# A change to a kernel

A Trainium2 kernel in raw Bass. Each change is traced through the code before it is run; then its result is given, and at the end why.

## The inputs

The reference program's inputs, by name, type and shape:

~~~text
x: float32 [16, 128, 512]
ctx_2048: float32 [16, 128, 512]
L0_attn_gamma: float32 [512]
L0_attn_Wq: float32 [512, 2048]
L0_attn_Wkv: float32 [512, 256]
L0_attn_Wo: float32 [2048, 512]
L0_xattn_w_in: float32 [384, 128]
L0_xattn_b_in: float32 [384]
L0_xattn_w_out: float32 [128, 128]
L0_xattn_b_out: float32 [128]
L0_xattn_w_ct: float32 [128, 128]
L0_xattn_b_ct: float32 [128]
L0_ffn_gate_w: float32 [2816, 512]
L0_ffn_down_w: float32 [512, 1408]
L0_ffn_gate_norm_w: float32 [512]
L0_ffn_down_norm_w: float32 [1408]
~~~

## The kernel

This version passes the check below. Parts that the changes do not touch are left out, as marked.

~~~python
import numpy as np
from contextlib import ExitStack
import concourse.bass as bass
from concourse import mybir
F32 = mybir.dt.float32
F32R = mybir.dt.float32r
BF16 = mybir.dt.bfloat16
ALU = mybir.AluOpType
ACT = mybir.ActivationFunctionType
AX = mybir.AxisListType
P = 128
B = 16
D = 512
KD = D // P
EPS = 1e-5
BIG = 1e30
H = 16
DH = 128
# ... lines 19 to 22 left out
F = 1408
KF = F // P
# ... lines 25 to 29 left out
def norm_scales(nc, t, again, ctx):
# ... lines 31 to 33 left out
    mean, var = t["mv"][:, :, 0], t["mv"][:, :, 1]
# ... lines 35 to 64 left out
def setup_attention(nc, t, dram):
    with ExitStack() as ctx:
        def sem(name):
            return ctx.enter_context(nc.semaphore(name))
# ... lines 69 to 80 left out
        norm_gpsimd, norm_vector = norm_scales(nc, t, True, ctx)
        block = ctx.enter_context(nc.Block())
        names = ("ident", "cos", "sinS")
        @block.sync
        def _(sp):
            for i in range(4):
                b = i * QUARTER
                sp.dma_start(t["X"][:, b:b + QUARTER, :], dram["x"][b:b + QUARTER].rearrange("b t d -> t b d")).then_inc(x_in[i], 16)
            for k in range(1, KD, 2):
                sp.dma_start(stage[:, k * NQ:(k + 1) * NQ], dram["Wq"][k * P:(k + 1) * P, :]).then_inc(wq_in[k], 16)
        @block.gpsimd
        def _(pool):
            with nc.allow_non_contiguous_dma(reason="512 numbers, once"):
                pool.dma_start(t["gamma"][:, :], dram["gamma"].rearrange("(k p) -> p k", p=P)).then_inc(gamma_in, 16)
            pool.dma_start(wkv[:, :, :], dram["Wkv"].rearrange("(k p) n -> p k n", p=P)).then_inc(wkv_in, 16)
            for k in range(0, KD, 2):
                pool.dma_start(stage[:, k * NQ:(k + 1) * NQ], dram["Wq"][k * P:(k + 1) * P, :]).then_inc(wq_in[k], 16)
            for name in names:
                pool.dma_start(t[name][:, :], dram[name]).then_inc(consts_in, 16)
            pool.dma_start(causal[:, :], dram["causal"]).then_inc(consts_in, 16)
            pool.memset(t["half"][:, :], -0.5).then_inc(const_set, 1)
            pool.memset(t["Dg"][:, :].bitcast(F32), 0.0).then_inc(const_set, 1)
            pool.wait_ge(const_set, 2)
            norm_gpsimd(pool)
        @block.scalar
        def _(act):
            act.wait_ge(gamma_in, 16)
            act.wait_ge(wkv_in, 16)
            for k in range(KD):
                act.activation(t["WkvH"][:, k, :], wkv[:, k, :], ACT.Copy, scale=t["gamma"][:, k:k + 1]).then_inc(hi_done, 1)
            for k in range(KD):
                act.wait_ge(wq_in[k], 16)
                act.activation(t["WqH"][:, k, :], stage[:, k * NQ:(k + 1) * NQ], ACT.Copy,
                               scale=t["gamma"][:, k:k + 1]).then_inc(hi_done, 1)
            act.wait_ge(consts_in, (len(names) + 1) * 16)
            act.activation(t["ident_b"][:, :], t["ident"][:, :], ACT.Copy)
            act.activation(t["causal"][:, :], causal[:, :], ACT.Copy)
            act.dma_start(t["Wo"][:, :, :], dram["Wo"].rearrange("(h p) n -> p h n", p=P)).then_inc(t["wo_in"], 16)
        @block.vector
        def _(dve):
            dve.memset(t["ones"][:, :], 1.0).then_inc(t["ones_set"], 1)
            dve.wait_ge(t["ones_set"], 1)
            dve.tensor_copy(t["onesR"][:, :], t["ones"][:, :])
            dve.wait_ge(gamma_in, 16)
            dve.wait_ge(wkv_in, 16)
            for k in range(KD):
                dve.wait_ge(hi_done, k + 1)
                dve.scalar_tensor_tensor(out=t["WkvL"][:, k, :], in0=wkv[:, k, :], scalar=t["gamma"][:, k:k + 1],
                                         in1=t["WkvH"][:, k, :].bitcast(F32), op0=ALU.mult, op1=ALU.subtract)
            for b in range(B):
                dve.wait_ge(x_in[b // QUARTER], 16)
                dve.bn_stats(t["stats"][:, b, :], t["X"][:, b, :]).then_inc(stats_done, 1)
            dve.wait_ge(stats_done, B)
            def low_parts(first):
                for k in (first, first + 1):
                    dve.wait_ge(wq_in[k], 16)
                    dve.wait_ge(hi_done, KD + k + 1)
                    dve.scalar_tensor_tensor(out=t["WqL"][:, k, :], in0=stage[:, k * NQ:(k + 1) * NQ],
                                             scalar=t["gamma"][:, k:k + 1], in1=t["WqH"][:, k, :].bitcast(F32),
                                             op0=ALU.mult, op1=ALU.subtract)
            norm_vector(dve, (lambda: low_parts(0), lambda: low_parts(2)))
def attention(nc, t):
    STEPS = U * NG
    TK = NG * P
    PAIRS = H // 2
# ... lines 146 to 149 left out
    with ExitStack() as ctx:
        def sb(name, shape, dt):
            return ctx.enter_context(nc.sbuf_tensor(f"a_{name}", shape, dt))
        def sem(name):
            return ctx.enter_context(nc.semaphore(f"a_{name}"))
        def bank(name):
            return ctx.enter_context(nc.psum_tensor(name, [P, 512], F32))
# ... lines 157 to 191 left out
        block = ctx.enter_context(nc.Block())
        def real(g):
            return not isinstance(g, int) or 0 <= g < G
# ... lines 195 to 224 left out
        def _(pe):
# ... lines 226 to 318 left out
        def _(act):
# ... lines 320 to 356 left out
        def _(pool):
            pool.sem_inc(dg_ready, DG0)
            pool.sem_inc(ql_ready, QL0)
            def rotated_low(g, par, r):
                pool.wait_ge(qh_ready, done(g, ROTS, r))
                pool.tensor_tensor(rot_dst(False, True, par, r), rbuf(par, r)[:, 0:rot_width(r)],
                                   rot_dst(True, False, par, r).bitcast(F32), ALU.subtract).then_inc(ql_ready, 1)
            def step(g, par, s):
                pg, ps = before(g, s, 1)
                if real(pg):
                    pool.wait_ge(ph_ready, done(pg, STEPS, ps))
                    pool.tensor_tensor(pl[:, :], pr[:, :], ph[:, :].bitcast(F32), ALU.subtract).then_inc(pl_ready, 1)
                if real(g):
                    pool.wait_ge(negm_ready, done(g, STEPS, s))
                    pool.wait_ge(s_shifted, free(g, STEPS, s))
                    pool.tensor_tensor(
                        Dg[0:32, :].rearrange("p (c i) -> p c i", i=32),
                        t["ident"][0:32, None, 0:32].to_broadcast([32, 16, 32]),
                        negm[:, :, None].to_broadcast([32, 16, 32]), ALU.mult).then_inc(dg_ready, 1)
                if s == STEPS - 2 and real(g + 1):
                    rotated_low(g + 1, 1 - par, 0)
                for pair_g, pair_par, m in pairs_at(g, par, s):
                    rotated_low(pair_g, pair_par, 1 + m)
            groups(pool, step)
        @block.vector
        def _(dve):
# ... lines 383 to 386 left out
            def rotate(g, par, r):
                n = KV + r
                width = rot_width(r)
# ... lines 390 to 395 left out
                def product(dst, lo, hi, to, table, signal=rot_parts):
                    dve.tensor_tensor(dst[to:to + hi - lo, 0:width].rearrange("p (j c) -> p j c", c=P),
                                      bank[lo:hi, 0:width].rearrange("p (j c) -> p j c", c=P),
                                      t[table][lo:hi, None, :].to_broadcast([hi - lo, tokens, P]),
                                      ALU.mult).then_inc(signal, 1)
# ... lines 401 to 407 left out
                dve.tensor_tensor(out, out, turned[:, 0:width], ALU.add).then_inc(rot_ready, 1)
# ... lines 409 to 419 left out
            def normalise(g, s):
                dve.wait_ge(rl_ready, done(g, STEPS, s, RL0))
                dve.wait_ge(y_full, free(g, STEPS, s))
                dve.tensor_tensor(oN[:, s % 2, :], Ob[:, :], rl[:, :], ALU.mult).then_inc(oN_ready, 1)
            def add_to_x(g, s):
# ... lines 425 to 428 left out
                dve.tensor_tensor(xb, xb, Yb[s % 2][:, :], ALU.add).then_inc(x_new, 1)
# ... lines 430 to 433 left out
            def step(g, par, s):
# ... lines 435 to 460 left out
                if s == STEPS - 4 and real(g + 1):
                    for j in range(NG):
                        b = (g + 1) * NG + j
                        row = t["X"][:, bass.ds(b, 1), :].rearrange("p a d -> p (a d)")
                        dve.tensor_scalar(xh[:, j, :], row, t["scale"][:, bass.ds(b, 1)], t["shift"][:, bass.ds(b, 1)],
                                          ALU.mult, ALU.add).then_inc(xh_ready, 1)
            groups(dve, step)
XH = 8
XD = P // XH
BAND = 64
TS = 64
NT = D // TS
PAIRS = XH // 2
WIN = 3 * TS
SLOTS = 8
Q_PARTS = (0, 1, 2, 0, 1, 0)
K_PARTS = (0, 0, 0, 1, 1, 2)
ROWS = len(Q_PARTS) * XD
# ... lines 479 to 485 stand in the diff
    return max(0, (tile - 1) * TS), min(D, (tile + 2) * TS)
def slot_of(p, hh):
    return p // 2 * 4 + hh * 2 + p % 2
def setup_cross(nc, t, dram):
    with ExitStack() as ctx:
        w_in = ctx.enter_context(nc.semaphore("w_in"))
        folded = ctx.enter_context(nc.semaphore("folded"))
        norm_gpsimd, norm_vector = norm_scales(nc, t, False, ctx)
        bv_out = ctx.enter_context(nc.psum_tensor("bv_out", [P, 512], F32))
        block = ctx.enter_context(nc.Block())
        band = ctx.enter_context(nc.sbuf_tensor("band_f32", [P, 3 * 4 * TS], F32))
        band_in = ctx.enter_context(nc.semaphore("band_in"))
        names = ("wqk", "bqk", "wv", "bv", "wout", "bout", "wct", "bct", "live")
        @block.scalar
        def _(act):
            act.dma_start(band[:, :], dram["band"]).then_inc(band_in, 16)
            act.wait_ge(band_in, 16)
            act.activation(t["band"][:, :], band[:, :], ACT.Copy)
        @block.sync
        def _(sp):
# ... lines 506 to 513 stand in the diff
            pe.matmul(bv_out[:, 0:1], t["wout"][:, :], t["bv"][:, :], start=True, stop=True).then_inc(folded, 1)
        @block.gpsimd
        def _(pool):
            norm_gpsimd(pool)
        @block.vector
        def _(dve):
# ... lines 520 to 527 stand in the diff
def real(b):
    return not isinstance(b, int) or 0 <= b < B
def cross(nc, t, dram):
    with ExitStack() as ctx:
        def sb(name, shape, dt):
            return ctx.enter_context(nc.sbuf_tensor(f"x_{name}", shape, dt))
        def sem(name):
            return ctx.enter_context(nc.semaphore(f"x_{name}"))
        Sm = ctx.enter_context(nc.psum_tensor("Sm", [P, 2, 512], F32))
        Se = ctx.enter_context(nc.psum_tensor("Se", [P, 2, 512], F32))
        XY = ctx.enter_context(nc.psum_tensor("XY", [P, 2, 512], F32))
        Ab = ctx.enter_context(nc.psum_tensor("Ab", [P, 512], F32))
        Bb = ctx.enter_context(nc.psum_tensor("Bb", [P, 512], F32))
        x1 = [sb(f"x1{i}", [P, D], F32) for i in range(2)]
        Q, K, Vw, mx = t["Q"], t["K"], t["Vw"], t["mx"]
        qp, kp = sb("qp", [P, 3, D], BF16), sb("kp", [P, 3, D], BF16)
        qr, kr = sb("qr", [P, D], F32), sb("kr", [P, D], F32)
        mr = [sb(f"mr{i}", [32, TS], F32) for i in range(2)]
        m3 = [sb(f"m3{i}", [32, 3, TS], BF16) for i in range(2)]
# ... lines 547 to 552 stand in the diff
                 "k": nc.dram_tensor("k_parts", (3, P, D), BF16, kind="Internal").ap()}
        x1_ready = sem("x1_ready")
        q_full, k_full, v_full, t_full = sem("q_full"), sem("k_full"), sem("v_full"), sem("t_full")
        out_full, wct_full, pv_full = sem("out_full"), sem("wct_full"), sem("pv_full")
        q_high, q_rest, q_mid, q_low = sem("q_high"), sem("q_rest"), sem("q_mid"), sem("q_low")
        k_high, k_rest, k_mid, k_low = sem("k_high"), sem("k_rest"), sem("k_mid"), sem("k_low")
        q_kept, k_kept, q_in, k_in = sem("q_kept"), sem("k_kept"), sem("q_in"), sem("k_in")
        m_high, m_rest, m_mid, m_low = sem("m_high"), sem("m_rest"), sem("m_mid"), sem("m_low")
        m_in = [sem(f"m_in{i}") for i in range(2)]
        sm_full, mx_ready, se_full, ex_ready = sem("sm_full"), sem("mx_ready"), sem("se_full"), sem("ex_ready")
        v_ready, o_ready, sums_ready = sem("v_ready"), sem("o_ready"), sem("sums_ready")
# ... lines 564 to 570 stand in the diff
            if count > 0:
                eng.wait_ge(signal, count)
        def steps(step):
            for b in range(-3, B + 3):
                step(b)
        @block.tensor
        def _(pe):
            def unit(S, rows, s, still, moving):
                p, hf = divmod(s, 2)
                for j in range(2):
                    first = 4 * hf + 2 * j
                    kind = {0: 0, NT - 2: 2}.get(first, 1)
                    masks = t["band"][:, kind * 4 * TS:(kind + 1) * 4 * TS].rearrange("p (a r c) -> p a r c", a=2, r=2)
                    for hh in range(2):
                        at = S[TS * hh:TS * hh + TS, j, 0:2 * WIN].rearrange("p (a w c) -> p a w c", a=2, w=3)[:, :, 0:3:2, :]
                        pe.matmul(at, t["ident_b"][:, TS * hh:TS * hh + TS], masks, start=True, stop=True, skip_group_check=True)
                for j in range(2):
                    for a in range(2):
                        tile = 4 * hf + 2 * j + a
                        lo, hi = window(tile)
                        col = a * WIN + lo - (tile - 1) * TS
                        for hh in range(2):
                            h = slot_of(p, hh)
                            mm = pe.matmul(S[TS * hh:TS * hh + TS, j, col:col + hi - lo],
                                           still[0:rows, h, tile * TS:(tile + 1) * TS], moving[0:rows, h, lo:hi],
                                           start=False, stop=True, skip_group_check=True)
                return mm
            def maximum_scores(b, s):
                if s == 0:
                    wait(pe, q_in, Q_IN * (b + 1))
                    wait(pe, k_in, K_IN * (b + 1))
                wait(pe, mx_ready, SLOTS * b + s)
                unit(Sm, ROWS, s, Q[b % 3], K[b % 3]).then_inc(sm_full, 1)
# ... lines 604 to 609 stand in the diff
                wait(pe, mx_ready, SLOTS * b + 4 * half + 4)
                pe.matmul(Bb[0:32, 0:TS], mx[:, half, 16:48], t["ident"][:, 0:TS], start=True, stop=False)
                pe.matmul(Bb[0:32, 0:TS], mx[:, half, 0:32], t["ident"][:, TS:P], start=False, stop=True).then_inc(t_full, 1)
# ... lines 613 to 616 left out
            def values(b, tiles):
                if tiles[0] == 0:
                    wait(pe, v_ready, b + 1)
                    wait(pe, q_rest, min(b + 4, B))
                    wait(pe, k_rest, min(b + 4, B))
# ... lines 622 to 624 left out
                for tile in tiles:
                    lo, hi = window(tile)
                    at = tile * WIN + lo - (tile - 1) * TS
# ... lines 628 to 634 left out
            def step(b):
                for s in range(SLOTS):
# ... lines 637 to 649 left out
                    if s == 2 and real(b - 2):
                        wait(pe, m_rest, min(2 * b + 2, 2 * B))
# ... lines 652 to 654 left out
                    if s == 3 and real(b + 1):
                        wait(pe, x1_ready, b + 2)
                        wait(pe, x_new, b - 2)
                        for c in range(KD):
                            mm = pe.matmul(Ab[:, c * P:(c + 1) * P], x1[(b + 1) % 2][:, c * P:(c + 1) * P], t["wv"][:, :],
                                           start=True, stop=True)
                        mm.then_inc(v_full, 1)
                    if s == 5 and real(b + 3):
                        wait(pe, o_ready, b)
# ... lines 664 to 669 stand in the diff
                        wait(pe, y_ready, b - 1)
                        pe.matmul(Ab[:, :], t["wct"][:, :], gate[:, :], start=True, stop=True).then_inc(wct_full, 1)
            steps(step)
        @block.scalar
        def _(act):
            act.preload_act_table_set("natural_log_exp_and_others")
            def exponentials(b, s):
                p, hf = divmod(s, 2)
# ... lines 678 to 682 left out
            def maxima_high(b, half):
                wait(act, t_full, 2 * b + half + 1)
                wait(act, m_in[half], M_IN * b)
                act.activation(m3[half][:, 0, :], Bb[0:32, 0:TS], ACT.Copy).then_inc(m_high, 1)
            def high(dst, half, b, full, kept, ready):
                wait(act, full, b + 1)
                wait(act, kept, 16 * b)
                act.activation(dst[:, 0, :], XY[:, half, :], ACT.Identity, bias=t["bqk"][:, half:half + 1]).then_inc(ready, 1)
            def middle(dst, rest, b, rest_ready, ready):
                wait(act, rest_ready, b + 1)
                act.activation(dst[:, 1, :], rest[:, :], ACT.Copy).then_inc(ready, 1)
            def step(b):
                for s in range(SLOTS):
                    if s == 1 and real(b):
                        maxima_high(b, 1)
                    if s == 3 and real(b - 1):
                        wait(act, pv_full, b)
                        wait(act, oN_ready, b - 1)
                        act.activation(oU[:, :, :], XY[:, :, :], ACT.Copy).then_inc(o_ready, 1)
                    if s == 4 and real(b - 2):
                        wait(act, out_full, b - 1)
                        wait(act, wct_full, b - 2)
                        act.activation(gate[:, :], Bb[:, :], ACT.Relu, bias=t["bo"][:, 0:1]).then_inc(gate_ready, 1)
# ... lines 706 to 714 left out
                    if s == 0 and real(b + 2):
                        middle(kp, kr, b + 2, k_rest, k_mid)
                    if s == 4 and real(b - 1):
                        wait(act, sums_ready, b)
                        act.activation(rl[:, :, :], rl[:, :, :], ACT.Ln).then_inc(ln_ready, 1)
                    if s == 5 and real(b - 1):
                        wait(act, ln_ready, b)
# ... lines 722 to 735 stand in the diff
            def maxima_low(b, half):
                n = 2 * b + half
                wait(pool, m_rest, n + 1)
                pool.tensor_tensor(m3[half][:, 1, :], mr[half][:, :], t["ones"][0:32, 0:TS], ALU.mult).then_inc(m_mid, 1)
                wait(pool, m_mid, n + 1)
                pool.tensor_tensor(m3[half][:, 2, :], mr[half][:, :], m3[half][:, 1, :], ALU.subtract).then_inc(m_low, 1)
            def low(dst, rest, b, mid, ready):
                wait(pool, mid, b + 1)
                pool.tensor_tensor(dst[:, 2, :], rest[:, :], dst[:, 1, :], ALU.subtract).then_inc(ready, 1)
# ... lines 745 to 750 stand in the diff
                    wait(pool, gate_ready, b - 1)
                    wait(pool, ctx_in, 16 * (b - 1))
                    pool.tensor_tensor(gate[:, :], gate[:, :], ctxb[:, :], ALU.mult).then_inc(y_ready, 1)
                if real(b + 1):
                    maxima_low(b + 1, 0)
                if real(b - 1):
                    wait(pool, rl_ready, 2 * b)
                    pool.tensor_tensor(oU[:, :, :], oU[:, :, :], rl[:, :, :], ALU.mult).then_inc(oU_scaled, 1)
                if real(b + 3):
                    low(qp, qr, b + 3, q_mid, q_low)
                if real(b - 1):
                    wait(pool, oU_scaled, b)
                    wait(pool, out_full, b - 1)
                    pool.tensor_tensor(oN[:, :], oU[:, 0, :], oU[:, 1, :], ALU.add).then_inc(oN_ready, 1)
            steps(step)
        @block.sync
        def _(sp):
            def keep(name, src, b, done_sem, read, runs, kept):
                wait(sp, read, runs * b)
                wait(sp, done_sem, b + 1)
                sp.dma_start(parts[name].rearrange("j p t -> p j t"), src[:, :, :]).then_inc(kept, 16)
            def spread(name, tiles, runs, b, kept, landed):
                wait(sp, kept, 16 * (b + 1))
                wait(sp, se_full, SLOTS * (b - 2))
                for to, first, n in runs:
                    sp.dma_start(tiles[b % 3][to * XD:(to + n) * XD, :, :].rearrange("r h t -> r (h t)"),
                                 parts[name][first:first + n].rearrange("j (d h) t -> (j d) (h t)", d=XD)).then_inc(landed, 16)
            def maxima_rows(b, half):
                wait(sp, m_low, 2 * b + half + 1)
# ... lines 780 to 800 stand in the diff
            def normalised(b):
                wait(dve, v_full, b - 1)
                dve.tensor_scalar(x1[b % 2][:, :], t["X"][:, b, :], t["scale"][:, b:b + 1], t["shift"][:, b:b + 1],
                                  ALU.mult, ALU.add).then_inc(x1_ready, 1)
            def rest(src, dst, half, b, high_ready, low_ready, ready):
                wait(dve, high_ready, b + 1)
                wait(dve, low_ready, b)
                dve.scalar_tensor_tensor(out=dst[:, :], in0=XY[:, half, :], scalar=t["bqk"][:, half:half + 1], in1=src[:, 0, :],
                                         op0=ALU.add, op1=ALU.subtract).then_inc(ready, 1)
            def maxima(b, s):
# ... lines 811 to 815 left out
                at = 16 + (p % 2) * NT + 4 * hf
# ... lines 817 to 823 left out
            def head_values(b, hh):
                wait(dve, v_full, b + 1)
                wait(dve, pv_full, b - 1)
                for odd in range(2):
                    dst = Vw[b % 2][TS * hh:TS * hh + TS, odd:NT:2, :].rearrange("p c (q u d) -> p c q u d", q=PAIRS, u=2)[:, :, :, hh, :]
                    src = Ab[TS * odd:TS * odd + TS, :].rearrange("p (c y q d) -> p c y q d", c=KD, y=2, q=PAIRS)[:, :, hh]
# ... lines 830 to 835 stand in the diff
            def step(b):
                if b == -3:
                    normalised(0)
                if b == -2:
                    normalised(1)
                for s in range(SLOTS):
                    if real(b + 1):
                        maxima(b + 1, s)
                    if s == 0:
                        if real(b - 3):
                            wait(dve, wct_full, b - 2)
                            dve.scalar_tensor_tensor(out=t["X"][:, b - 3, :], in0=Ab[:, :], scalar=t["bct"][:, 0:1], in1=t["X"][:, b - 3, :],
                                                     op0=ALU.add, op1=ALU.add).then_inc(x_new, 1)
# ... lines 849 to 861 left out
                        head_values(b + 1, 1)
                        maxima_rest(b + 1, 0)
                    if s == 6 and real(b + 3):
# ... lines 865 to 870 stand in the diff
                            for at in (first, first + 8):
                                if at < B - 2:
                                    statistics(at)
                if b == B + 1:
                    statistics(B - 2)
                if b == B + 2:
                    statistics(B - 1)
            steps(step)
# ... lines 879 to 975 stand in the diff
        def sb(name, shape, dt):
            return ctx.enter_context(nc.sbuf_tensor(f"f_{name}", shape, dt))
        def sem(name):
            return ctx.enter_context(nc.semaphore(f"f_{name}"))
        Gb = [ctx.enter_context(nc.psum_tensor(f"Gb{i}", [P, 512], F32)) for i in range(2)]
        Ub = [ctx.enter_context(nc.psum_tensor(f"Ub{i}", [P, 512], F32)) for i in range(2)]
        T1 = ctx.enter_context(nc.psum_tensor("T1", [P, 1024], BF16))
        T2 = ctx.enter_context(nc.psum_tensor("T2", [P, 2048], BF16))
        Yb = ctx.enter_context(nc.psum_tensor("Yf", [P, 512], F32))
        xn = sb("xn", [P, D], F32)
# ... lines 986 to 1013 left out
        block = ctx.enter_context(nc.Block())
# ... lines 1015 to 1025 left out
        def _(pe):
            def gate_up(b, par, c):
                lo, hi = CHUNKS[c]
# ... lines 1029 to 1065 left out
        def _(act):
            act.preload_act_table(ACT.Silu)
            def silu_chunk(b, par, c):
                lo, hi = CHUNKS[c]
# ... lines 1070 to 1074 left out
            def squares(b, c):
                lo, hi = CHUNKS[c]
# ... lines 1077 to 1081 left out
                act.activation(sq[:, 0:hi - lo], h[:, lo:hi], ACT.Square, accum_out=ss[:, c:c + 1]).then_inc(ss_ready, 1)
            def step(b, par):
# ... lines 1084 to 1089 left out
                if real(b - 1):
                    act.wait_ge(t2_full, done(b - 1, 1, 0))
                    act.activation(hqT[:, :], T2[:, 0:F], ACT.Copy).then_inc(hqT_ready, 1)
# ... lines 1093 to 1106 left out
        def _(pool):
            def step(b, par):
                if real(b):
                    for c, (lo, hi) in enumerate(CHUNKS):
                        pool.wait_ge(h_ready, done(b, NC, c, H0))
                        if c == 0 and later(b):
                            pool.wait_ge(hq_ready, b)
                        pool.tensor_tensor(hg[:, lo:hi], h[:, lo:hi], t["g2"][:, lo:hi], ALU.mult).then_inc(hg_ready, 1)
                    pool.wait_ge(hms_ready, done(b, 1, 0))
                    pool.tensor_tensor(rms[:, :], hms[:, :], t["half"][:, :], ALU.pow).then_inc(rms_ready, 1)
                if real(b + 3):
                    pool.wait_ge(xn_ready, done(b + 3, 1, 0))
                    if later(b + 3):
                        pool.wait_ge(xq_ready, b + 3)
                    pool.tensor_tensor(xg[:, :], xn[:, :], t["g1"][:, :], ALU.mult).then_inc(xg_ready, 1)
                if real(b - 1):
                    pool.wait_ge(ys_ready, done(b - 1, 1, 0))
                    x = t["X"][:, bass.ds(b - 1, 1), :].rearrange("p a d -> p (a d)")
                    pool.tensor_tensor(x, x, ys[:, :], ALU.add).then_inc(x_done, 1)
            sequences(pool, step)
        @block.sync
        def _(sp):
            with sp.Fori(0, B) as b:
                sp.wait_ge(x_done, b + 1)
                sp.dma_start(out[bass.ds(b, 1), :, :].rearrange("a t d -> t (a d)"),
                             t["X"][:, bass.ds(b, 1), :].rearrange("p a d -> p (a d)")).then_inc(out_done, 16)
            sp.wait_ge(out_done, 16 * B)
        @block.vector
        def _(dve):
# ... lines 1136 to 1141 left out
                dve.tensor_scalar(xn[:, :], row("X", b), t["scale"][:, bass.ds(b, 1)], t["shift"][:, bass.ds(b, 1)],
                                  ALU.mult, ALU.add).then_inc(xn_ready, 1)
            def quantise_rows(b, part):
                if part == 0:
                    dve.wait_ge(xg_ready, done(b, 1, 0))
                    dve.tensor_reduce(amax[:, :], xg[:, :], AX.X, ALU.max, apply_absolute_value=True).then_inc(x_chain, 1)
                    dve.wait_ge(x_chain, done(b, 5, 0))
                    dve.tensor_scalar(abound[:, :], amax[:, :], EPS, None, ALU.max).then_inc(x_chain, 1)
                    dve.wait_ge(x_chain, done(b, 5, 1))
                    dve.reciprocal(ainv[:, :], abound[:, :]).then_inc(x_chain, 1)
                elif part == 1:
                    dve.wait_ge(x_chain, done(b, 5, 2))
                    dve.tensor_scalar(ascale[:, :], ainv[:, :], 127.0, None, ALU.mult).then_inc(x_chain, 1)
                elif part == 2:
                    dve.wait_ge(x_chain, done(b, 5, 3))
                    dve.tensor_scalar(xr[:, :], xg[:, :], ascale[:, 0:1], MAGIC, ALU.mult, ALU.add).then_inc(x_chain, 1)
                else:
# ... lines 1159 to 1161 left out
                    dve.tensor_scalar(xq[:, :], xr[:, :], -MAGIC, 127.0, ALU.add, ALU.min).then_inc(xq_ready, 1)
            def row_factor(b, par):
                if not isinstance(b, int) or b >= 2:
                    dve.wait_ge(h_ready, (b - 1) * NC + H0)
                dve.tensor_scalar(f1[:, par:par + 1], abound[:, :], t["wf"][:, 0:1], None, ALU.mult).then_inc(f1_ready, 1)
            def hidden(b, par, c):
                lo, hi = CHUNKS[c]
# ... lines 1169 to 1175 left out
                dve.scalar_tensor_tensor(out=h[:, lo:hi], in0=Ub[i][:, 0:hi - lo], scalar=f1[:, par:par + 1],
                                         in1=silu[i][:, 0:hi - lo], op0=ALU.mult, op1=ALU.mult).then_inc(h_ready, 1)
            HC = 9
            def hidden_maximum(b, c):
                lo, hi = CHUNKS[c]
                dve.wait_ge(hg_ready, done(b, NC, c))
                dve.tensor_reduce(hparts[:, c:c + 1], hg[:, lo:hi], AX.X, ALU.max, apply_absolute_value=True).then_inc(h_chain, 1)
            def sum_squares(b):
                dve.wait_ge(ss_ready, done(b, NC, NC - 1))
                dve.tensor_reduce(hsum[:, :], ss[:, 0:NC], AX.X, ALU.add).then_inc(h_chain, 1)
            def mean_square(b):
                dve.wait_ge(h_chain, done(b, HC, 2))
                dve.tensor_scalar(hms[:, :], hsum[:, :], 1.0 / F, EPS, ALU.mult, ALU.add).then_inc(hms_ready, 1)
            def quantise_hidden(b, par):
                dve.wait_ge(h_chain, done(b, HC, 3))
                dve.tensor_reduce(hmax[:, :], hparts[:, :], AX.X, ALU.max).then_inc(h_chain, 1)
                dve.wait_ge(h_chain, done(b, HC, 4))
                dve.wait_ge(rms_ready, done(b, 1, 0))
                dve.tensor_scalar(hbound[:, :], hmax[:, :], rms[:, 0:1], EPS, ALU.mult, ALU.max).then_inc(h_chain, 1)
                dve.wait_ge(h_chain, done(b, HC, 5))
                dve.reciprocal(hinv[:, :], hbound[:, :]).then_inc(h_chain, 1)
                if not isinstance(b, int) or b >= 2:
                    dve.wait_ge(ys_ready, b - 1)
                dve.tensor_scalar(f2[:, par:par + 1], hbound[:, :], t["wf"][:, 1:2], None, ALU.mult).then_inc(f2_ready, 1)
                dve.wait_ge(h_chain, done(b, HC, 6))
                dve.tensor_scalar(hscale[:, :], hinv[:, :], rms[:, 0:1], 127.0, ALU.mult, ALU.mult).then_inc(h_chain, 1)
                dve.wait_ge(h_chain, done(b, HC, 7))
                dve.tensor_scalar(hr[:, :], hg[:, :], hscale[:, 0:1], MAGIC, ALU.mult, ALU.add).then_inc(h_chain, 1)
# ... lines 1204 to 1206 left out
                dve.tensor_scalar(hq[:, :], hr[:, :], -MAGIC, 127.0, ALU.add, ALU.min).then_inc(hq_ready, 1)
# ... lines 1208 to 1236 left out
def program(nc, dram, out):
    with ExitStack() as ctx:
        def sb(name, shape, dt):
            return ctx.enter_context(nc.sbuf_tensor(name, shape, dt))
        t = {
            "X": sb("X", [P, B, D], F32),
            "ident": sb("ident", [P, P], F32), "ident_b": sb("ident_b", [P, P], BF16),
            "ones": sb("ones", [P, P], F32),
# ... lines 1245 to 1247 left out
        t["wo_in"] = ctx.enter_context(nc.semaphore("wo_in"))
        t["ones_set"] = ctx.enter_context(nc.semaphore("ones_set"))
        for name in ("ve", "r1", "r2", "r3", "scale", "shift"):
            t[name] = sb(name, [P, B], F32)
        with ExitStack() as own:
            def sa(name, shape, dt):
                t[name] = own.enter_context(nc.sbuf_tensor(name, shape, dt))
            sa("cos", [P, P], F32)
            sa("onesR", [P, P], F32R)
            sa("Dg", [P, 512], F32R)
            sa("sinS", [P, P], F32)
            sa("causal", [P, P], BF16)
            sa("gamma", [P, KD], F32)
            sa("WqH", [P, KD, NQ], F32R)
            sa("WqL", [P, KD, NQ], F32R)
            sa("WkvH", [P, KD, 2 * DH], F32R)
            sa("WkvL", [P, KD, 2 * DH], F32R)
# ... lines 1265 to 1275 stand in the diff
            sa("band", [P, 3 * 4 * TS], BF16)
            sa("wqk", [P, 2 * P], F32)
            sa("bqk", [P, 2], F32)
            sa("wv", [P, P], F32)
            sa("bv", [P, 1], F32)
            sa("wout", [P, P], F32)
            sa("live", [P, 2], F32)
            sa("mx", [P, 2, 48], F32)
            sa("bout", [P, 1], F32)
# ... lines 1285 to 1291 stand in the diff
            setup_cross(nc, t, dram)
            cross(nc, t, dram)
# ... lines 1294 to 1304 stand in the diff
    inv = (1.0 / 10000.0 ** (np.arange(0, DH, 2, dtype=np.float32) / np.float32(DH))).astype(np.float32)
    angle = np.arange(P, dtype=np.float32)[None, :] * inv[:, None]
    cos, sin = np.cos(angle), np.sin(angle)
# ... lines 1308 to 1318 left out
def cross_layout(w_in, b_in, w_out, b_out, w_ct, b_ct):
    cols = (np.arange(XD)[:, None] + np.arange(XH)[None, :] * XD).reshape(-1)
    cols = np.concatenate([cols, P + cols])
    w_in, w_out = np.asarray(w_in), np.asarray(w_out)
# ... lines 1323 to 1336 left out
def kernel(**inputs):
# ... lines 1338 to 1344 left out
    dram = {name[3:]: nc.dram_tensor(name, a.shape, mybir.dt.from_np(a.dtype), kind="ExternalInput").ap()
# ... lines 1346 to 1350 left out
~~~

## The check

Each version is built for the chip and then run in the instruction-level simulator with its race detector on. The run must end, and the outputs must be finite and agree with the reference within bounds. A version can fail by a data race, a semaphore race, a deadlock, NaN or inf, wrong values, a read of memory that it has not written, or a refusal by the build. The simulator fills memory that was never written with NaN and refuses most reads of bytes that still belong to an earlier tile.

## Change 1, to the kernel above

~~~diff
--- before.py
+++ after.py
@@ -479,7 +479,11 @@
 SHIFTED = ROWS + 3
 Q_RUNS = ((0, 0, 3), (3, 0, 2), (5, 0, 1))
 K_RUNS = ((0, 0, 1), (1, 0, 1), (2, 0, 2), (4, 1, 2))
-GATE_PIECES = 8
+PIECES = [(0, i * F, (i + 1) * F) for i in range(2 * KD)] + [(1, a * D, min(a + 3, KF) * D) for a in range(0, KF, 3)]
+WIDEST = max(hi - lo for _, lo, hi in PIECES)
+GATES = 2 * KD
+SUM_STEP, QUANT_STEP = 0, 6
+MAGIC = 1.5 * 2.0 ** 23
 RING = 6
 VALUE_TILES = ((0, 1, 2), (3, 4, 5), (6, 7))
 def window(tile):
@@ -506,8 +510,6 @@
             for name in names:
                 sp.dma_start(t[name][:, :], dram[name]).then_inc(w_in, 16)
             sp.wait_ge(w_in, 16 * len(names))
-            sp.dma_start(t["gate_f32"][:, :].rearrange("p (k n) -> p k n", k=KD),
-                         dram["gateT"].rearrange("(k p) n -> p k n", p=P)).then_inc(t["gate_in"], 16)
         @block.tensor
         def _(pe):
             pe.wait_ge(w_in, 16 * len(names))
@@ -520,8 +522,6 @@
             norm_vector(dve, (lambda: dve.memset(t["Vw"][1][:, :, :], 1.0),))
             dve.memset(t["Vw"][0][:, :, :], 1.0)
             dve.memset(t["mx"][:, :, :], 0.0)
-            for k in t["K"]:
-                dve.memset(k[ROWS:SHIFTED, :, :], 1.0)
             dve.wait_ge(w_in, 16 * len(names))
             dve.wait_ge(folded, 1)
             dve.tensor_tensor(t["bo"][:, :], bv_out[:, 0:1], t["bout"][:, :], ALU.add)
@@ -547,6 +547,9 @@
         ex = sb("ex", [P, RING, NT * WIN], F32)
         oU, rl = sb("oU", [P, 2, D], F32), sb("rl", [P, 2, D], F32)
         oN = sb("oN", [P, D], F32)
+        w_stage = [sb(f"w_stage{i}", [P, WIDEST], F32) for i in range(2)]
+        w_part = sb("w_part", [P, len(PIECES)], F32)
+        w_size, w_mean, w_inv = sb("w_size", [P, 2], F32), sb("w_mean", [P, 2], F32), sb("w_inv", [P, 2], F32)
         gate = sb("gate", [P, D], F32)
         ctxb = sb("ctxb", [P, D], F32)
         parts = {"q": nc.dram_tensor("q_parts", (3, P, D), BF16, kind="Internal").ap(),
@@ -564,7 +567,15 @@
         ln_ready, rl_ready = sem("ln_ready"), sem("rl_ready")
         oU_scaled, oN_ready = sem("oU_scaled"), sem("oN_ready")
         gate_ready, ctx_in, y_ready, x_new = sem("gate_ready"), sem("ctx_in"), sem("y_ready"), sem("x_new")
+        w_in = [sem(f"w_in{i}") for i in range(2)]
+        w_summed, w_sized, w_total, w_chain = sem("w_summed"), sem("w_sized"), sem("w_total"), sem("w_chain")
+        w_rounded, w_whole, k_ones = sem("w_rounded"), sem("w_whole"), sem("k_ones")
         block = ctx.enter_context(nc.Block())
+        def summed_at(b):
+            return [n for n in (2 * (b - SUM_STEP), 2 * (b - SUM_STEP) + 1) if 0 <= n < len(PIECES)]
+        def quantised_at(b):
+            return [n for n in (2 * (b - QUANT_STEP), 2 * (b - QUANT_STEP) + 1) if 0 <= n < len(PIECES)]
+        TOTALS = {SUM_STEP + GATES // 2: 0, SUM_STEP + len(PIECES) // 2: 1}
         Q_IN, K_IN = 16 * len(Q_RUNS), 16 * len(K_RUNS)
         M_IN = 16 * 3
         def wait(eng, signal, count):
@@ -604,6 +615,8 @@
             def shifted_scores(b, s):
                 if s % 4 == 0:
                     wait(pe, m_in[s // 4], M_IN * (b + 1))
+                if (b, s) == (0, 0):
+                    wait(pe, k_ones, len(K))
                 wait(pe, ex_ready, SLOTS * b + s)
                 unit(Se, SHIFTED, s, K[b % 3], Q[b % 3]).then_inc(se_full, 1)
             def maxima_turned(b, half):
@@ -664,6 +677,13 @@
                         project(b + 3, 0).then_inc(q_full, 1)
                     if s == 6 and real(b + 3):
                         project(b + 3, 1).then_inc(k_full, 1)
+                    if s == 6 and b in TOTALS:
+                        i = TOTALS[b]
+                        wait(pe, v_ready, b + 2)
+                        wait(pe, w_sized, i + 1)
+                        pe.matmul(Ab[:, 0:1], t["ones"][:, :], w_size[:, i:i + 1], start=True, stop=True).then_inc(w_total, 1)
+                    if s == 7 and b in TOTALS:
+                        wait(pe, w_chain, 2 * TOTALS[b] + 1)
                     if s == 7 and real(b - 2):
                         wait(pe, v_ready, min(b + 2, B))
                         wait(pe, x_new, b - 2)
@@ -722,14 +742,19 @@
                         for hh in range(2):
                             act.activation(rl[:, hh, :], rl[:, hh, :], ACT.Exp, scale=-1.0,
                                            bias=t["live"][:, hh:hh + 1]).then_inc(rl_ready, 1)
-                    if b == B - 1:
-                        if s == 0:
-                            act.wait_ge(t["gate_in"], 16)
-                        else:
-                            act.wait_ge(t["gate_sized"], s)
-                        n = KD * 2 * F // GATE_PIECES
-                        act.activation(t["junk"][:, :], t["gate_f32"][:, s * n:(s + 1) * n], ACT.Abs,
-                                       accum_out=t["gate_part"][:, s:s + 1]).then_inc(t["gate_sized"], 1)
+                    for n in summed_at(b):
+                        if s == 1 + n % 2:
+                            i, lo, hi = PIECES[n]
+                            wait(act, w_in[n % 2], 16 * (n // 2 + 1))
+                            wait(act, w_summed, n)
+                            act.activation(w_stage[n % 2][:, 0:hi - lo], w_stage[n % 2][:, 0:hi - lo], ACT.Abs,
+                                           accum_out=w_part[:, n:n + 1]).then_inc(w_summed, 1)
+                    for n in quantised_at(b):
+                        if s == 1 + n % 2:
+                            i, lo, hi = PIECES[n]
+                            wait(act, w_rounded, n + 1)
+                            act.activation((t["gateQ"], t["downQ"])[i][:, lo:hi], w_stage[n % 2][:, 0:hi - lo], ACT.Copy,
+                                           bias=-MAGIC).then_inc(w_whole, 1)
             steps(step)
         @block.gpsimd
         def _(pool):
@@ -745,6 +770,12 @@
             def step(b):
                 if real(b + 2):
                     low(kp, kr, b + 2, k_mid, k_low)
+                if b == -1:
+                    wait(pool, k_low, b + 3)
+                    for i in range(len(K)):
+                        wait(pool, k_ones, i)
+                        pool.memset(K[i][ROWS:SHIFTED, :, :], 1.0).then_inc(k_ones, 1)
+                    wait(pool, k_ones, len(K))
                 if real(b):
                     maxima_low(b, 1)
                 if real(b - 2):
@@ -780,21 +811,37 @@
                 for k in range(3):
                     to = bass.AP(Q[b % 3], (ROWS + k) * XH * D + half * 4 * D, [[XH * D, 1], [TS, 32], [1, TS]])
                     sp.dma_start(to, m3[half][:, k, :]).then_inc(m_in[half], 16)
+            def load(n):
+                i, lo, hi = PIECES[n]
+                if i == 0:
+                    k, at = divmod(lo, 2 * F)
+                    src = dram["gateT"][k * P:(k + 1) * P, at:at + hi - lo]
+                    sp.dma_start(w_stage[n % 2][:, 0:hi - lo], src).then_inc(w_in[n % 2], 16)
+                else:
+                    src = dram["downT"][lo // D * P:hi // D * P, :].rearrange("(k p) n -> p k n", p=P)
+                    sp.dma_start(w_stage[n % 2][:, 0:hi - lo].rearrange("p (k n) -> p k n", n=D), src).then_inc(w_in[n % 2], 16)
             def step(b):
-                if real(b + 2):
-                    keep("k", kp, b + 2, k_low, k_in, K_IN, k_kept)
-                if real(b):
-                    maxima_rows(b, 1)
                 if real(b - 2):
                     wait(sp, y_ready, b - 2)
                     sp.dma_start(ctxb[:, :], dram["ctx"][b - 2]).then_inc(ctx_in, 16)
                 if real(b + 2):
                     spread("q", Q, Q_RUNS, b + 2, q_kept, q_in)
+                    keep("k", kp, b + 2, k_low, k_in, K_IN, k_kept)
+                if real(b):
+                    maxima_rows(b, 1)
+                if real(b + 2):
                     spread("k", K, K_RUNS, b + 2, k_kept, k_in)
                 if real(b + 1):
                     maxima_rows(b + 1, 0)
                 if real(b + 3):
                     keep("q", qp, b + 3, q_low, q_in, Q_IN, q_kept)
+                for n in summed_at(b + 1):
+                    wait(sp, w_summed, n - 1)
+                    load(n)
+                for n in quantised_at(b + 1):
+                    wait(sp, w_summed, len(PIECES))
+                    wait(sp, w_whole, n - 1)
+                    load(n)
             steps(step)
         @block.vector
         def _(dve):
@@ -830,6 +877,29 @@
                     ins = dve.tensor_copy(dst, src)
                 if hh == 1:
                     ins.then_inc(v_ready, 1)
+            def factors(i):
+                n = (GATES, len(PIECES))[i]
+                width = (KD * 2 * F, KF * D)[i]
+                wait(dve, w_total, i + 1)
+                dve.tensor_scalar(w_mean[:, i:i + 1], Ab[:, 0:1], 1.0 / (P * width), EPS, ALU.mult, ALU.max).then_inc(w_chain, 1)
+                wait(dve, w_chain, 2 * i + 1)
+                dve.reciprocal(w_inv[:, i:i + 1], w_mean[:, i:i + 1]).then_inc(w_chain, 1)
+                dve.tensor_scalar(t["wf"][:, i:i + 1], w_mean[:, i:i + 1], 1.0 / 127.0, None, ALU.mult)
+                wait(dve, w_chain, 2 * i + 2)
+            def size(i):
+                first, last = ((0, GATES), (GATES, len(PIECES)))[i]
+                wait(dve, w_summed, last)
+                dve.tensor_reduce(w_size[:, i:i + 1], w_part[:, first:last], AX.X, ALU.add).then_inc(w_sized, 1)
+            def offset(n):
+                i, lo, hi = PIECES[n]
+                piece = w_stage[n % 2][:, 0:hi - lo]
+                wait(dve, w_in[n % 2], 16 * ((len(PIECES) + n) // 2 + 1))
+                dve.tensor_scalar(piece, piece, w_inv[:, i:i + 1], MAGIC, ALU.mult, ALU.add).then_inc(w_rounded, 1)
+            def clip(n):
+                i, lo, hi = PIECES[n]
+                piece = (t["gateQ"], t["downQ"])[i][:, lo:hi]
+                wait(dve, w_whole, n + 1)
+                dve.tensor_scalar(piece, piece, 1.0, -1.0, ALU.min, ALU.max)
             def statistics(b):
                 wait(dve, x_new, b + 1)
                 dve.bn_stats(t["stats"][:, b, :], t["X"][:, b, :])
@@ -865,6 +935,15 @@
                         rest(qp, qr, 0, b + 3, q_high, q_low, q_rest)
                     if s == 7 and real(b + 3):
                         rest(kp, kr, 1, b + 3, k_high, k_low, k_rest)
+                    if s == 3 and b in TOTALS:
+                        size(TOTALS[b])
+                    if s == 6 and b in TOTALS:
+                        factors(TOTALS[b])
+                    for n in quantised_at(b):
+                        if s == n % 2:
+                            offset(n)
+                        if s == 2 + 5 * (n % 2):
+                            clip(n)
                     if b >= B - 1 and s % 2 == 1:
                         first = (b - B + 1) * 4 + s // 2
                         if b < B + 1 and first < B - 2:
@@ -879,97 +958,22 @@
 CHUNKS = [(c, min(F, c + 512)) for c in range(0, F, 512)]
 NC = len(CHUNKS)
 assert NC == 3
-MAGIC = 1.5 * 2.0 ** 23
 def setup_ffn(nc, t, dram):
     with ExitStack() as ctx:
-        def sem(name):
-            return ctx.enter_context(nc.semaphore(name))
-        WIDTHS = (KD * 2 * F, KF * D)
-        PIECE = 2816
-        PIECES = [(i, a) for i, n in enumerate(WIDTHS) for a in range(0, n, PIECE)]
-        GATE = WIDTHS[0] // PIECE
-        w = [t["gate_f32"], ctx.enter_context(nc.sbuf_tensor("down_f32", [P, WIDTHS[1]], F32))]
-        q = (t["gateQ"], t["downQ"])
-        junk = ctx.enter_context(nc.sbuf_tensor("down_junk", [P, PIECE], F32))
-        down_part = ctx.enter_context(nc.sbuf_tensor("down_part", [P, 2], F32))
-        size = ctx.enter_context(nc.sbuf_tensor("wsize", [P, 2], F32))
-        mean = ctx.enter_context(nc.sbuf_tensor("wmean", [P, 2], F32))
-        inv = ctx.enter_context(nc.sbuf_tensor("winv", [P, 2], F32))
-        total = ctx.enter_context(nc.psum_tensor("wtotal", [P, 512], F32))
-        down_in, rows_in = sem("down_in"), sem("rows_in")
-        half_sized, part_sized, sized, summed = sem("half_sized"), sem("part_sized"), sem("sized"), sem("summed")
-        chain, rounded, whole = sem("chain"), sem("rounded"), sem("whole")
+        rows_in = ctx.enter_context(nc.semaphore("rows_in"))
         norm_gpsimd, norm_vector = norm_scales(nc, t, True, ctx)
         block = ctx.enter_context(nc.Block())
         @block.sync
         def _(sp):
-            sp.dma_start(w[1][:, :].rearrange("p (k n) -> p k n", k=KF), dram["downT"].rearrange("(k p) n -> p k n", p=P)).then_inc(down_in, 16)
-            sp.wait_ge(down_in, 16)
+            sp.dma_start(t["g1"][:, :], dram["g1"].rearrange("(a n) -> a n", a=1).to_broadcast([P, D])).then_inc(rows_in, 16)
+            sp.dma_start(t["g2"][:, :], dram["g2"].rearrange("(a n) -> a n", a=1).to_broadcast([P, F])).then_inc(rows_in, 16)
+            sp.wait_ge(rows_in, 32)
         @block.gpsimd
         def _(pool):
             norm_gpsimd(pool)
-            pool.dma_start(t["g1"][:, :], dram["g1"].rearrange("(a n) -> a n", a=1).to_broadcast([P, D])).then_inc(rows_in, 16)
-            pool.dma_start(t["g2"][:, :], dram["g2"].rearrange("(a n) -> a n", a=1).to_broadcast([P, F])).then_inc(rows_in, 16)
-            pool.wait_ge(rows_in, 32)
-        @block.tensor
-        def _(pe):
-            for i in range(2):
-                pe.wait_ge(sized, i + 1)
-                pe.matmul(total[:, i:i + 1], t["ones"][:, :], size[:, i:i + 1], start=True, stop=True).then_inc(summed, 1)
-        @block.scalar
-        def _(act):
-            def take_offset(n):
-                i, a = PIECES[n]
-                act.wait_ge(rounded, n + 1)
-                act.activation(q[i][:, a:a + PIECE], w[i][:, a:a + PIECE], ACT.Copy, bias=-MAGIC).then_inc(whole, 1)
-            for n in range(GATE):
-                take_offset(n)
-            act.wait_ge(down_in, 16)
-            act.activation(junk[:, :], w[1][:, 0:PIECE], ACT.Abs, accum_out=down_part[:, 0:1]).then_inc(half_sized, 1)
-            for n in range(GATE, len(PIECES)):
-                take_offset(n)
         @block.vector
         def _(dve):
-            def factors(i):
-                dve.wait_ge(summed, i + 1)
-                dve.tensor_scalar(mean[:, i:i + 1], total[:, i:i + 1], 1.0 / (P * WIDTHS[i]), EPS, ALU.mult, ALU.max).then_inc(chain, 1)
-                dve.wait_ge(chain, 2 * i + 1)
-                dve.reciprocal(inv[:, i:i + 1], mean[:, i:i + 1]).then_inc(chain, 1)
-                dve.tensor_scalar(t["wf"][:, i:i + 1], mean[:, i:i + 1], 1.0 / 127.0, None, ALU.mult)
-                dve.wait_ge(chain, 2 * i + 2)
-            def offset(n):
-                i, a = PIECES[n]
-                piece = w[i][:, a:a + PIECE]
-                dve.tensor_scalar(piece, piece, inv[:, i:i + 1], MAGIC, ALU.mult, ALU.add).then_inc(rounded, 1)
-            def clip(n):
-                i, a = PIECES[n]
-                piece = q[i][:, a:a + PIECE]
-                dve.wait_ge(whole, n + 1)
-                dve.tensor_scalar(piece, piece, 1.0, -1.0, ALU.min, ALU.max)
-            dve.tensor_reduce(size[:, 0:1], t["gate_part"][:, :], AX.X, ALU.add).then_inc(sized, 1)
-            factors(0)
-            def offsets():
-                offset(0)
-                offset(1)
-            def offsets_and_clips():
-                for n in range(2, GATE):
-                    offset(n)
-                    clip(n - 2)
-            def size_half():
-                dve.wait_ge(down_in, 16)
-                dve.tensor_reduce(down_part[:, 1:2], w[1][:, PIECE:], AX.X, ALU.add, apply_absolute_value=True).then_inc(part_sized, 1)
-            norm_vector(dve, (offsets, offsets_and_clips))
-            size_half()
-            dve.wait_ge(part_sized, 1)
-            dve.wait_ge(half_sized, 1)
-            dve.tensor_reduce(size[:, 1:2], down_part[:, :], AX.X, ALU.add).then_inc(sized, 1)
-            factors(1)
-            offset(GATE)
-            offset(GATE + 1)
-            clip(GATE - 2)
-            clip(GATE - 1)
-            clip(GATE)
-            clip(GATE + 1)
+            norm_vector(dve)
 def ffn(nc, t, out):
     H0 = 2
     with ExitStack() as ctx:
@@ -1265,11 +1269,10 @@
             sa("Wo", [P, H, D], F32)
             setup_attention(nc, t, dram)
             attention(nc, t)
-        gate_stack = ctx.enter_context(ExitStack())
-        t["gate_f32"] = gate_stack.enter_context(nc.sbuf_tensor("gate_f32", [P, KD * 2 * F], F32))
-        t["gate_part"] = gate_stack.enter_context(nc.sbuf_tensor("gate_part", [P, GATE_PIECES], F32))
-        t["gate_in"] = gate_stack.enter_context(nc.semaphore("gate_in"))
-        t["gate_sized"] = gate_stack.enter_context(nc.semaphore("gate_sized"))
+        weights = ctx.enter_context(ExitStack())
+        t["gateQ"] = weights.enter_context(nc.sbuf_tensor("gateQ", [P, KD * 2 * F], BF16))
+        t["downQ"] = weights.enter_context(nc.sbuf_tensor("downQ", [P, KF * D], BF16))
+        t["wf"] = weights.enter_context(nc.sbuf_tensor("wf", [P, 2], F32))
         with ExitStack() as own:
             def sa(name, shape, dt):
                 t[name] = own.enter_context(nc.sbuf_tensor(name, shape, dt))
@@ -1285,7 +1288,6 @@
             sa("bo", [P, 1], F32)
             sa("wct", [P, P], F32)
             sa("bct", [P, 1], F32)
-            sa("junk", [P, KD * 2 * F // GATE_PIECES], BF16)
             t["Vw"] = [own.enter_context(nc.sbuf_tensor(f"Vw{i}", [P, NT, P], F32)) for i in range(2)]
             t["Q"] = [own.enter_context(nc.sbuf_tensor(f"Q{i}", [P, XH, D], BF16)) for i in range(3)]
             t["K"] = [own.enter_context(nc.sbuf_tensor(f"K{i}", [P, XH, D], BF16)) for i in range(3)]
@@ -1294,11 +1296,8 @@
         with ExitStack() as own:
             def sa(name, shape, dt):
                 t[name] = own.enter_context(nc.sbuf_tensor(name, shape, dt))
-            sa("gateQ", [P, KD * 2 * F], BF16)
-            sa("downQ", [P, KF * D], BF16)
             sa("g1", [P, D], F32)
             sa("g2", [P, F], F32)
-            sa("wf", [P, 2], F32)
             setup_ffn(nc, t, dram)
             ffn(nc, t, out)
 def constants():
~~~

### Trace

1. The hunks in order.
 - Constants: `GATE_PIECES` goes; `PIECES`, `WIDEST`, `GATES`, `SUM_STEP, QUANT_STEP = 0, 6` and `MAGIC` arrive.
 - `setup_cross`: the `gate_f32` load and the DVE memset of `K[96:99]` go.
 - `cross` allocations: two `w_stage`, `w_part`, three small tiles, nine semaphores, and the `summed_at`/`quantised_at`/`TOTALS` schedule.
 - PE: a `k_ones` wait, a total matmul into `Ab[:, 0:1]`, a `w_chain` wait at s = 7.
 - ACT: Abs sums and offset removal per piece replace the `junk` loop.
 - Pool: memset of `K[i][ROWS:SHIFTED]` at b = -1.
 - SP: `step` reordered, `load` added.
 - DVE: `factors`, `size`, `offset`, `clip`.
 - `setup_ffn`: quantisation removed, `g1`/`g2` loaded from SP.
 - `program`: `gateQ`, `downQ`, `wf` move to an outer stack; `gate_f32`, `gate_part`, `junk` and two semaphores go.

2. Piece arithmetic. 2·KD = 8 gate pieces of 1408 cover 11264 = KD·2·F. Down starts at a = 0, 3, 6, 9, giving (0,1536), (1536,3072), (3072,4608), (4608,5632). The total is 12 and WIDEST is 1536. Sums run at b = 0..5, quantisation at b = 6..11, and `TOTALS` is {4: 0, 6: 1}. The loop runs b = -3..18, so every piece is reached.

3. Do the loads match the layout? Gate n = 3: lo = 4224, `divmod(lo, 2 * F)` = (1, 1408), so rows 128:256, columns 1408:2816, landing at `gateQ` 4224 = 1·2816+1408. Down n = 11: rows 9·128 to 11·128 = 1408, two blocks of 512 into `w_stage[1][:, 0:1024]`. These agree with the removed `(k n)` layouts. Readers use only `0:hi - lo`, so no unwritten tail is read.

4. Staging reuse, sum phase. SP at b = -1 loads 0 and 1 with no effective wait. Load 2 at b = 0 waits `w_summed` 1, that is, piece 0 summed. ACT waits `w_in[n % 2]` at 16·(n//2+1): 16 for n = 0, 32 for n = 2, 96 for n = 10. Could two DMAs share one semaphore in flight, which the Trainium skill's DMA page warns of? Load n+2 follows `w_summed` n+1, whose instruction had already waited for load n's full 16, and parities have separate semaphores. So no.

5. Staging reuse, quantisation. SP at b = 5 waits `w_summed` 12 before loads 0 and 1; load 2 waits `w_whole` 1. DVE `offset(0)` waits 16·(12//2+1) = 112, the seventh even load; n = 11 waits 16·(23//2+1) = 192, the twelfth odd load. `offset` raises `w_rounded`, ACT waits n+1, writes the bf16 slice and raises `w_whole`; `clip` waits n+1. Every hand-over has its completion increment, and each semaphore other than `w_in` has a single incrementing engine.

6. Are the factors ready? `size(0)` at b = 4, s = 3 waits `w_summed` 8, from ACT at b = 3. `size(1)` at b = 6 waits 12, from b = 5. `w_inv[:, 0:1]` is finished at b = 4, s = 6 and first read at b = 6; column 1 is finished at b = 6, s = 6 and first read at b = 10. The DVE page says that program order does not make a same-engine read safe; `wait(dve, w_chain, 2 * i + 1)` and `2 * i + 2` stand before the reads of `w_mean` and `w_inv`.

7. Does the total matmul trample bank `Ab`? At s = 3 PE writes `Ab` for batch b+1; `head_values` reads it and raises `v_ready` to b+2, which the new matmul awaits. The previous context result left by way of `x_new`, awaited at s = 3. Next writer: the s = 7 matmul, held by `wait(pe, w_chain, 2 * TOTALS[b] + 1)`, raised by the very DVE instruction that reads `Ab[:, 0:1]`. With i = 1 that is 3, following 2 from i = 0. `start=True` clears the bank's bits, but no group is open there. No collision.

8. Can PE and DVE lock there? PE s = 6 needs `w_sized` (DVE s = 3) and `v_ready` from `head_values(b + 1, 1)`, printed before the s = 6 work; its exact s is left out. DVE s = 6 runs `rest(qp, ...)`, needing the s = 5 projection, then awaits `w_total`. PE s = 7 awaits DVE s = 6. No printed edge points backwards.

9. Does the SP order make a cycle? New order at step b: context, spread q(b+2), keep k(b+2), rows (b,1), spread k, rows (b+1,0), keep q(b+3), loads. Spread q needs `q_kept` 16·(b+3), issued at step b-1, and `se_full` 8·b, all of batch b-1. Rows (b,1) are first needed by batch b at s = 4, after that count. Keep k needs `k_low` from Pool's first action at step b, itself from ACT s = 0, whose score rows (b,0) left SP at step b-1. The context wait `y_ready` b-2 is met by Pool's step b-1. First trips: b = -3 keeps q0, b = -2 spreads q0 and keeps and spreads k0, b = -1 does batch 1. No cycle.

10. Do the loads at the tail of SP's step starve a consumer? ACT at step b, s = 2 needs SP step b-1 complete. Its last non-load wait is `q_low` for b+2, from Pool step b-1, fed by DVE s = 6 of step b-1 and an ACT `middle` call in left-out lines. Pool's call `low(qp, qr, b + 3, ...)` inside step b places that in the same step. The loads' own waits, such as `w_summed` 2b, are met at ACT step b-1, s = 2. DVE `offset` at s = 0 has the same backward direction.

11. `K` ones. ROWS = 96, SHIFTED = 99. Spread writes rows 0..95 (last run 64..95) and maximum scores read 0..95, so Pool's memset is disjoint from both. At b = -1 `wait(pool, k_low, b + 3)` asks 2, and `low(kp, kr, 1)` just above gives the second increment. `k_ones` climbs 0, 1, 2, 3; PE waits 3 at (0,0), before the first 99-row read of any `K`. The old memset had no wait to be orphaned.

12. Operands. Abs and Copy sit in every activation set according to the Trainium skill's ScalarE page, so no table is missing under the preloaded set. Pool's new memset is in SBUF; DVE has one PSUM input in `factors`. `t["ones"]` is F32 like `w_size`. `w_part[:, 8]` may be written while columns 0..7 are reduced: disjoint bytes.

13. Space in `cross`: removed 45056 + 32 + 2816 = 47904; added 22528 + 11264 + 8 + 12288 + 48 + 24 = 46160. It shrinks by about 1.7 KiB, and PSUM stays at eight banks. `ffn` loses `gate_f32` too.

14. `setup_ffn`. `g1` and `g2` load on SP with a wait to 32 before the block ends; a plain broadcast source with no cast suits that queue. `gateQ`, `downQ` and `wf` were written in `cross` and live in the outer stack. No removed semaphore is still waited on in printed lines. `norm_vector(dve)` drops the second argument; its definition is left out, so a default cannot be confirmed.

15. Weighing. No fault was met. The riskiest new access is the total in `Ab`, closed on one side by `wait(pe, v_ready, b + 2)` and on the other by the s = 7 `w_chain` wait. The remaining risk lies in left-out lines: the signature of `norm_vector` and the exact slots of some ACT and DVE calls. The forecast is a pass.

Verdict before the run: it passes the check (chance of passing: 83 in 100).

### Result

The version passed the check. It also gave the right result on a Trainium2 chip.

## Why change 1 passed

A near version failed with a semaphore race:

~~~text
SemaphoreRace: Activation (I-9259) waits for semaphore $190 x_w_in >= 16, which can be met by SP (I-10343) (incremented it to 16) and also by SP (I-10344) (incremented it to 32): on hardware the wait may pass after either.
~~~

From that version to this one:

~~~diff
--- before.py
+++ after.py
@@ -568,5 +568,6 @@
         oU_scaled, oN_ready = sem("oU_scaled"), sem("oN_ready")
         gate_ready, ctx_in, y_ready, x_new = sem("gate_ready"), sem("ctx_in"), sem("y_ready"), sem("x_new")
-        w_in, w_summed, w_sized, w_total, w_chain = sem("w_in"), sem("w_summed"), sem("w_sized"), sem("w_total"), sem("w_chain")
+        w_in = [sem(f"w_in{i}") for i in range(2)]
+        w_summed, w_sized, w_total, w_chain = sem("w_summed"), sem("w_sized"), sem("w_total"), sem("w_chain")
         w_rounded, w_whole, k_ones = sem("w_rounded"), sem("w_whole"), sem("k_ones")
         block = ctx.enter_context(nc.Block())
@@ -745,5 +746,5 @@
                         if s == 1 + n % 2:
                             i, lo, hi = PIECES[n]
-                            wait(act, w_in, 16 * (n + 1))
+                            wait(act, w_in[n % 2], 16 * (n // 2 + 1))
                             wait(act, w_summed, n)
                             act.activation(w_stage[n % 2][:, 0:hi - lo], w_stage[n % 2][:, 0:hi - lo], ACT.Abs,
@@ -816,8 +817,8 @@
                     k, at = divmod(lo, 2 * F)
                     src = dram["gateT"][k * P:(k + 1) * P, at:at + hi - lo]
-                    sp.dma_start(w_stage[n % 2][:, 0:hi - lo], src).then_inc(w_in, 16)
+                    sp.dma_start(w_stage[n % 2][:, 0:hi - lo], src).then_inc(w_in[n % 2], 16)
                 else:
                     src = dram["downT"][lo // D * P:hi // D * P, :].rearrange("(k p) n -> p k n", p=P)
-                    sp.dma_start(w_stage[n % 2][:, 0:hi - lo].rearrange("p (k n) -> p k n", n=D), src).then_inc(w_in, 16)
+                    sp.dma_start(w_stage[n % 2][:, 0:hi - lo].rearrange("p (k n) -> p k n", n=D), src).then_inc(w_in[n % 2], 16)
             def step(b):
                 if real(b - 2):
@@ -893,5 +894,5 @@
                 i, lo, hi = PIECES[n]
                 piece = w_stage[n % 2][:, 0:hi - lo]
-                wait(dve, w_in, 16 * (len(PIECES) + n + 1))
+                wait(dve, w_in[n % 2], 16 * ((len(PIECES) + n) // 2 + 1))
                 dve.tensor_scalar(piece, piece, w_inv[:, i:i + 1], MAGIC, ALU.mult, ALU.add).then_inc(w_rounded, 1)
             def clip(n):
~~~

The easiest place to break is the hand-over from SP's loads to their readers. At b = -1 SP issues `load(0)` and `load(1)` together, because `wait(sp, w_summed, n - 1)` asks for -1 and 0, which `wait` skips. Both transfers are therefore in flight at once.

In the near version both raised one `w_in`, and ACT awaited `16 * (n + 1)`. The message matches this: Activation (I-9259) waits for `x_w_in` >= 16, which SP (I-10343) brings to 16 and SP (I-10344) to 32. These are likely loads 0 and 1. The DMA page gives the rule: engines finish independently, so part of the second load's increments can fill the first load's count. ACT could then sum a `w_stage[0]` that had not fully landed.

`w_in = [sem(f"w_in{i}") for i in range(2)]` separates the parities. Within a parity, `load(n + 2)` awaits `w_summed` n + 1. That is piece n's sum, whose own instruction had awaited load n's full 16. In the second phase `w_whole` plays that part, through `w_rounded` and `offset`'s wait. The counts follow: 16 for n = 0, 96 for n = 10, 112 for the first offset and 192 for the last.

The chip run reported for this version also gave the right result.

The trace in hindsight. Step 4 decided it: it asked whether two DMAs share a semaphore in flight and closed that by parity and by `w_summed`. Step 5 did the same for the second phase.

Step 10 holds in "such as `w_summed` 2b, are met at ACT step b-1, s = 2", since it speaks of SP step b-1. That step's loads wait for 2b - 1 and 2b, met at ACT step b-1, s = 1 and s = 2. No cycle follows, since ACT step b needs only the loads of SP step b-1.

The pass settles the doubt over `norm_vector(dve)` in step 14. Steps 8 and 10 rested partly on left-out lines for exact slots; the run ended without deadlock.

To carry over. When a change streams pieces through two staging buffers by DMA, list which loads can be in flight together. Check that each has its own semaphore, unless every wait on a shared one counts them all. Check also that the next load on a semaphore waits for the last reader of its buffer, and is ordered after the wait for the previous full count or after the increments that the wait counted.
